# A change to a kernel

A Trainium2 kernel in raw Bass. Each change is traced through the code before it is run; then its result is given, and at the end why.

## The inputs

From the reference program:

~~~python
kernel_name = 'mk_decoder_postln_d2_seqx_r8_c4d401'
~~~

The reference program's inputs, by name, type and shape:

~~~text
x: float32 [16, 128, 128]
ctx_1024: float32 [16, 128, 128]
L0_attn_past_states: float32 [2, 1, 256, 128]
L0_attn_Wq: float32 [128, 128]
L0_attn_bq: float32 [128]
L0_attn_Wk: float32 [128, 128]
L0_attn_bk: float32 [128]
L0_attn_Wv: float32 [128, 128]
L0_attn_bv: float32 [128]
L0_attn_Wo: float32 [128, 128]
L0_attn_bo: float32 [128]
L0_attn_Wrq: float32 [128, 128]
L0_attn_brq: float32 [128]
L0_attn_Wrk: float32 [128, 128]
L0_attn_brk: float32 [128]
L0_attn_Wrv: float32 [128, 128]
L0_attn_brv: float32 [128]
L0_attn_Wg: float32 [256, 128]
L0_attn_bg: float32 [128]
L0_xattn_Wq: float32 [128, 128]
L0_xattn_bq: float32 [128]
L0_xattn_Wk: float32 [128, 128]
L0_xattn_bk: float32 [128]
L0_xattn_Wv: float32 [128, 128]
L0_xattn_bv: float32 [128]
L0_xattn_Wo: float32 [128, 128]
L0_xattn_bo: float32 [128]
L0_ffn_centroids: float32 [16, 128]
L0_ffn_expert_biases: float32 [16]
L0_ffn_Wr: float32 [16, 128, 128]
L0_ffn_br: float32 [16, 128]
L0_ffn_Ws: float32 [2, 128, 128]
L0_ffn_bs: float32 [2, 128]
L1_attn_g: float32 [1]
L1_attn_uv_w: float32 [640, 128]
L1_attn_gamma: float32 [2, 128]
L1_attn_beta: float32 [2, 128]
L1_attn_w_rel: float32 [255]
L1_attn_o_w: float32 [128, 256]
L1_attn_res_scale: float32 [128]
L1_xattn_Wq: float32 [128, 128]
L1_xattn_Wk: float32 [128, 128]
L1_xattn_Wv: float32 [128, 128]
L1_ffn_Wg: float32 [8, 128]
L1_ffn_ln_scale: float32 [8, 128]
L1_ffn_ln_bias: float32 [8, 128]
L1_ffn_W1: float32 [8, 128, 32]
L1_ffn_b1: float32 [8, 32]
L1_ffn_W2: float32 [8, 32, 128]
L1_ffn_b2: float32 [8, 128]
~~~

## The kernel

This version passes the check below. Parts that the changes do not touch are left out, as marked.

~~~python
from contextlib import ExitStack
import numpy as np
import concourse.bass as bass
from concourse import mybir
F32 = mybir.dt.float32
BF16 = mybir.dt.bfloat16
ALU = mybir.AluOpType
ACT = mybir.ActivationFunctionType
AX_X = mybir.AxisListType.X
P = 128
B = 16
NH, HD = 16, 8
NJ = NH // 2
SLOTS = 6
ROWS = SLOTS * 2 * HD
# ... lines 16 to 19 left out
NE = 16
HEAD_SCALE = float(np.float32(1.0) / np.sqrt(np.float32(HD)))
# ... lines 22 to 25 left out
def has(i, back):
    return not isinstance(i, int) or i >= back
def cap(v, most=B):
    return min(v, most) if isinstance(v, int) else v
def pipelined(eng, stages):
    deepest = max(lag for lag, _ in stages)
    peel = deepest + 2 + deepest % 2
    def step(n, parity):
        for lag, stage in stages:
            i = n - lag
            if not isinstance(i, int) or 0 <= i < B:
                stage(i, (parity - lag) % 2)
    for n in range(min(peel, B)):
        step(n, n)
    if peel < B:
        with eng.Fori(peel // 2, B // 2) as half:
            step(half * 2, 0)
            step(half * 2 + 1, 1)
    for n in range(B, B + deepest):
        step(n, n)
# ... lines 46 to 65 left out
    def after(self, name, count):
        return self[name], self.counted[name] + count
class Chip:
    pass
def declare(nc, ctx):
    c = Chip()
    c.nc = nc
    def sb(name, shape, dt=F32):
        return ctx.enter_context(nc.sbuf_tensor(name, shape, dt))
# ... lines 75 to 130 left out
    c.head_mask = sb("head_mask", [P, 2])
# ... lines 132 to 138 left out
    c.out_T = sb("out_T", [P, B * P])
    c.rq = sb("rq", [P, B, P])
    c.shared = sb("shared", [P, (NJ * B * P + NH * NP_PAST * S_PAST) // 2])
    n_q = NJ * B * P // 2
    c.rQT = c.shared[:, 0:n_q].bitcast(BF16).rearrange("p (j t) -> p j t", j=NJ)
# ... lines 144 to 149 left out
    c.rest = sb("rest", [P, 2, 2 * P])
    c.parts = sb("parts", [P, 2, 2, NJ, ROWS], BF16)
    c.QT = sb("QT", [P, 2, NJ, P], BF16)
    c.KT = sb("KT", [P, 2, NH, P], BF16)
# ... lines 154 to 157 left out
    c.recip = sb("recip", [P, 2, NH])
    c.ctx = sb("ctx", [P, 2, P])
# ... lines 160 to 189 left out
    c.u2 = late([P, 2, 2, P])
    c.v2 = late([P, 2, 2 * P])
    c.turned = late([P, 2, 2, P])
    c.turned2 = late([P, 2, 2, P])
    c.rope = late([P, 2, 2, P])
    c.biased = late([P, 2, P])
    c.kern = late([P, 2, P])
    c.h = late([P, 2, 2, P])
    c.qkv1 = late([P, 2, 3 * P])
    c.probs1 = late([P, 2, P])
    c.probs1_T = late([P, 2, P])
    c.small = late([P, 2, 4])
    c.choice = late([P, 3 * 8])
    c.mask = sb("mask", [P, 2, P], BF16)
    c.mask_T = late([P, 2, P], BF16)
    c.hid = late([P, 2, 2, P])
    c.masked = late([P, 2, 2, P])
    c.banks = ctx.enter_context(nc.psum_tensor("banks", [P, 8, 512], F32))
    c.misc = c.banks[:, 0, :]
    c.ctx_bank = c.banks[:, 1, :]
    c.max_banks = [c.banks[:, 2, :], c.banks[:, 3, :]]
    c.score_banks = [c.banks[:, 4, :], c.banks[:, 5, :]]
    c.score_pairs = [c.banks[:, 4:6, :].rearrange("p a b -> p (a b)"), c.banks[:, 6:8, :].rearrange("p a b -> p (a b)")]
    c.turn_bank = c.banks[:, 6, :]
    c.proj_bank = c.banks[:, 7, :]
    c.sem = s = Signals(lambda name: ctx.enter_context(nc.semaphore(name)))
    s.own("load_", "weights")
    s.own("set_", "memset bias")
    s.own("past_", "proj k v hi rest mid lo turned kt")
    s.own("self_", "x0 x1")
    s.own("cross_", "x0 x1")
    s.own("one_", "kv0 kv1")
    s.own("rq_", "hi rest mid lo turned qt")
    s.own("rec_", "maxprod max negmax max_turned max_rows score exp pv ctx o_turned recip norm ctx_sum "
                  "ctx_turned ctx_t out_pair gate_prod tanh gate diff mixed mix out_turned y stats")
    s.own("prep_", "a b c d")
    s.own("tables_", "gau")
# ... lines 227 to 235 stand in the diff
                 "out stats"),
        ("one_", "x_norm keep x_turned x_t proj qkv score max bias probs recip turned probs_t pv out stats"),
        ("top_", "x_norm keep x_turned x_t logits_prod logits choice*4 mask turned mask_t rows hidden gelu masked "
                 "out_prod out stats"),
    ])
    s.share([("ln%d_" % n, "var=7 std=1 rstd=1 scale2=1 aux=7 aux_std=1" if n == 3 else
              "var=7 std=1 rstd=1 scale2=1 aux=6 aux_std=1" if n == 5 else
              "var=7 std=1 rstd=1 scale2=0 aux=0 aux_std=0") for n in range(1, 7)])
    return c
Q_HI, Q_MID, Q_LO = slice(2, 5), slice(1, 6, 4), slice(0, 1)
K_HI, K_MID, K_LO = slice(0, 3), slice(3, 6, 2), slice(4, 5)
def slots(parts, which):
    return parts.rearrange("p j (s w) -> p j s w", s=SLOTS)[:, :, which, :]
def spread(x, n):
    return x.rearrange("p (j w) -> p j w", j=NJ).unsqueeze(2).broadcast_to([P, NJ, n, 2 * HD])
def pairs(x):
    return x.rearrange("p (j w) -> p j w", j=NJ)
def one_slot(parts, which):
    return parts.rearrange("p j (s w) -> p j s w", s=SLOTS)[:, :, which, :]
def lags(ph):
    return (1, 2, 3, 4) if ph == "cross_" else (0, 1, 2, 3)
def attention_pe(c, pe, ph):
    nc, s = c.nc, c.sem
    cross = ph == "cross_"
    A, Bs, C, D = lags(ph)
    misc_read = "out" if cross else "rq"
    def project(i, u):
        pe.wait_ge(*s.after(ph + "x%d" % u, (i - u) * 8 + 16))
        if cross:
            pe.wait_ge(*s.after(ph + "x_t", i + 1))
            nc.tensor.matmul(c.proj_bank[:, P:3 * P], c.kv_T[:, u, :], c.w_xkv[:, :], start=True, stop=True)
            nc.tensor.matmul(c.proj_bank[:, 0:P], c.x_T[:, u, :], c.w_xq[:, :],
                             start=True, stop=True).then_inc(s[ph + "proj"], 1)
            return
        if has(i, 1):
            pe.wait_ge(*s.after(ph + "v", i))
        nc.tensor.matmul(c.proj_bank[:, 0:3 * P], c.x_T[:, u, :], c.w_qkv[:, :],
                         start=True, stop=True).then_inc(s[ph + "proj"], 1)
    def turn_x(i, u):
        pe.wait_ge(*s.after(ph + "x_norm", i + 1))
        if has(i, 1):
            pe.wait_ge(*s.after(ph + "v", i))
        nc.tensor.transpose(c.proj_bank[:, 3 * P:4 * P], c.x_n[:, u, :], c.ident_f[:, :]).then_inc(s[ph + "x_turned"], 1)
    def turn_q(i, u):
# ... lines 280 to 285 stand in the diff
        last.then_inc(s[ph + "q_turned"], 1)
    def turn_k(i, u):
        pe.wait_ge(*s.after(ph + "qt", i + 1))
        for j in range(NJ):
            last = nc.tensor.transpose(c.turn_bank.bitcast(BF16)[0:ROWS, j * P:(j + 1) * P],
                                       c.parts[:, u, 1, j, :], c.ident_b[:, :])
        last.then_inc(s[ph + "k_turned"], 1)
    def max_scores(k):
        def stage(i, u):
# ... lines 295 to 300 stand in the diff
                last = nc.tensor.matmul(c.max_banks[k % 2][:, (j % 2) * PAIR:(j % 2 + 1) * PAIR],
                                        c.QT[0:ROWS, u, j, :], c.KT[0:ROWS, u, 2 * j:2 * j + 2, :],
                                        start=True, stop=True)
            last.then_inc(s[ph + "maxprod"], 1)
        return stage
    def turn_max(i, u):
        pe.wait_ge(*s.after(ph + "max", i * 4 + 4))
        if has(i, 2):
            pe.wait_ge(*s.after(ph + misc_read, i - 1))
        nc.tensor.transpose(c.misc.bitcast(BF16)[ROWS:P, 0:P], c.negmax[:, u, :], c.ident_b[:, :])\
            .then_inc(s[ph + "max_turned"], 1)
    def scores(k):
        def stage(i, u):
            if k == 0:
                pe.wait_ge(*s.after(ph + "max_rows", i + 1))
            if k >= 2 or has(i, 1):
                pe.wait_ge(*s.after(ph + "exp", i * 4 + (k - 1)))
            for q in range(4):
                h = 4 * k + q
                last = nc.tensor.matmul(c.score_banks[k % 2][:, q * P:(q + 1) * P], c.KT[:, u, h, :],
                                        c.QT[:, u, h // 2, :], start=True, stop=True)
            last.then_inc(s[ph + "score"], 1)
        return stage
    def values(k):
        def stage(i, u):
            pe.wait_ge(*s.after(ph + "exp", i * 4 + k + 1))
            if k == 0 and has(i, 1):
                pe.wait_ge(*s.after(ph + "ctx", i))
            for q in range(4):
                last = nc.tensor.matmul(c.ctx_bank[HV * q:HV * (q + 1), k * P:(k + 1) * P],
                                        c.V[:, u, 4 * k + q, :], c.probs[:, k, q * P:(q + 1) * P],
                                        start=True, stop=True)
            last.then_inc(s[ph + "pv"], 1)
        return stage
    def turn_ctx(i, u):
        pe.wait_ge(*s.after(ph + "ctx", i + 1))
        pe.wait_ge(*s.after(ph + "max_rows", cap(i + 2)))
        if has(i, 1):
            pe.wait_ge(*s.after(ph + misc_read, i))
        for g in range(4):
            last = nc.tensor.transpose(c.misc[:, g * P:(g + 1) * P], c.o_T[:, u, g * P:(g + 1) * P],
                                       c.ident_f[:, :])
        last.then_inc(s[ph + "o_turned"], 1)
    def turn_norm(i, u):
        pe.wait_ge(*s.after(ph + "norm", i + 1))
        nc.tensor.transpose(c.misc[:, 0:P], c.ctx[:, u, :], c.ident_f[:, :]).then_inc(s[ph + "ctx_turned"], 1)
    def project_out(i, u):
        pe.wait_ge(*s.after(ph + "ctx_t", i + 1))
        if cross:
            nc.tensor.matmul(c.misc[:, 0:P], c.ctx_T[:, u, :], c.w_xo[:, :],
                             start=True, stop=True).then_inc(s[ph + "out_T"], 1)
            return
        nc.tensor.matmul(c.misc[:, 0:P], c.w_o[:, :], c.ctx_T[:, u, :],
                         start=True, stop=True).then_inc(s[ph + "out_T"], 1)
    def project_rq(i, u):
        pe.wait_ge(*s.after(ph + "out", i + 1))
# ... lines 357 to 367 stand in the diff
    A, Bs, C, D = lags(ph)
    def high(i, u):
        act.wait_ge(*s.after(ph + "qk", i + 1))
        if has(i, 2):
            act.wait_ge(*s.after(ph + "k_turned", i - 1))
        nc.scalar.copy(slots(c.parts[:, u, 0], Q_HI), spread(c.qk[:, u, 0:P], 3))
        nc.scalar.copy(slots(c.parts[:, u, 1], K_HI), spread(c.qk[:, u, P:2 * P], 3)).then_inc(s[ph + "hi"], 1)
    def middle(i, u):
        act.wait_ge(*s.after(ph + "rest", i + 1))
        nc.scalar.copy(slots(c.parts[:, u, 0], Q_MID), spread(c.rest[:, u, 0:P], 2))
        nc.scalar.copy(slots(c.parts[:, u, 1], K_MID), spread(c.rest[:, u, P:2 * P], 2)).then_inc(s[ph + "mid"], 1)
    def exp(k):
        def stage(i, u):
            act.wait_ge(*s.after(ph + "score", i * 4 + k + 1))
            if has(i, 1):
                act.wait_ge(*s.after(ph + "pv", i * 4 + (k - 3)))
            nc.scalar.activation(c.probs[:, k, 0:4 * P], c.score_banks[k % 2], ACT.Exp,
                                 scale=HEAD_SCALE).then_inc(s[ph + "exp"], 1)
        return stage
    def copy_q(i, u):
        act.wait_ge(*s.after(ph + "q_turned", i + 1))
        if has(i, 2):
# ... lines 390 to 395 stand in the diff
            act.wait_ge(*s.after(ph + "o_turned", i - 1))
        nc.scalar.copy(c.o_T[:, u, :], c.ctx_bank).then_inc(s[ph + "ctx"], 1)
    def copy_norm(i, u):
        act.wait_ge(*s.after(ph + "ctx_turned", i + 1))
        if has(i, 2):
            act.wait_ge(*s.after(ph + "out_T", i - 1))
        nc.scalar.copy(c.ctx_T[:, u, :], c.misc[:, 0:P]).then_inc(s[ph + "ctx_t"], 1)
    def copy_out(i, u):
        act.wait_ge(*s.after(ph + "out_T", i + 1))
        if has(i, 2):
            act.wait_ge(*s.after(ph + "rq_proj", i - 1))
            act.wait_ge(*s.after(ph + "keep", i - 1))
        nc.scalar.activation(c.out_Ts[:, u, :], c.misc[:, 0:P], ACT.Identity, bias=c.b_o[:, 0:1])\
            .then_inc(s[ph + "out"], 1)
    def copy_x(i, u):
        act.wait_ge(*s.after(ph + "x_turned", i + 1))
        if has(i, 2):
# ... lines 413 to 419 stand in the diff
    cross = ph == "cross_"
    A, Bs, C, D = lags(ph)
    bias = c.b_xqkv if cross else c.b_qkv
    def add_bias(i, u):
        dve.wait_ge(*s.after(ph + "proj", i + 1))
        if has(i, 2):
            dve.wait_ge(*s.after(ph + "hi", i - 1))
        nc.vector.tensor_tensor(c.qk[:, u, :], c.proj_bank[:, 0:2 * P], bias[:, 0:2 * P], ALU.add)\
            .then_inc(s[ph + "qk"], 1)
    def add_v_bias(i, u):
        if has(i, 2):
            dve.wait_ge(*s.after(ph + "pv", i * 4 - 4))
        nc.vector.tensor_tensor(c.V[:, u, :, 0:HD], c.proj_bank[:, 2 * P:3 * P].rearrange("p (h d) -> p h d", h=NH),
                                bias[:, 2 * P:3 * P].rearrange("p (h d) -> p h d", h=NH), ALU.add)\
            .then_inc(s[ph + "v"], 1)
    def rest(i, u):
        dve.wait_ge(*s.after(ph + "hi", i + 1))
        if has(i, 2):
            dve.wait_ge(*s.after(ph + "mid", i - 1))
        both = c.parts[:, u].rearrange("p g j (s w) -> p (g j) s w", s=SLOTS)[:, :, 2, :]
        nc.vector.tensor_tensor(c.rest[:, u].rearrange("p (j w) -> p j w", w=2 * HD),
                                c.qk[:, u].rearrange("p (j w) -> p j w", w=2 * HD), both, ALU.subtract)\
            .then_inc(s[ph + "rest"], 1)
    def low(i, u):
        dve.wait_ge(*s.after(ph + "mid", i + 1))
        nc.vector.tensor_tensor(one_slot(c.parts[:, u, 0], 0), pairs(c.rest[:, u, 0:P]),
# ... lines 446 to 458 stand in the diff
            dve.wait_ge(*s.after(ph + "maxprod", i * 4 + k + 1))
            if k == 0 and has(i, 2):
                dve.wait_ge(*s.after(ph + "max_turned", i - 1))
            nc.vector.tensor_reduce(c.negmax[:, u, 4 * k:4 * k + 4],
                                    c.max_banks[k % 2].rearrange("p (h t) -> p h t", h=4), AX_X, ALU.max,
                                    negate=True).then_inc(s[ph + "max"], 1)
        return stage
    def max_rows(i, u):
        dve.wait_ge(*s.after(ph + "max_turned", i + 1))
        if has(i, 2):
            dve.wait_ge(*s.after(ph + "score", i * 4 - 4))
        nc.vector.tensor_copy(c.QT[ROWS:P, u], c.misc.bitcast(BF16)[ROWS:P, 0:P].unsqueeze(1)
                              .broadcast_to([P - ROWS, NJ, P])).then_inc(s[ph + "max_rows"], 1)
    def normalise(i, u):
        dve.wait_ge(*s.after(ph + "o_turned", i + 1))
        turned = c.misc.rearrange("p (h v) -> p h v", h=NH)
        nc.vector.reciprocal(c.recip[:, u, :], turned[:, :, HD]).then_inc(s[ph + "recip"], 1)
        dve.wait_ge(*s.after(ph + "recip", i + 1))
        if has(i, 2):
            dve.wait_ge(*s.after(ph + "ctx_turned", i - 1))
        nc.vector.scalar_tensor_tensor(c.ctx[:, u, :].rearrange("p (h d) -> p h d", h=NH), turned[:, :, 0:HD],
                                       2.0 if cross else 1.0,
                                       c.recip[:, u, :].unsqueeze(2).broadcast_to([P, NH, HD]), ALU.mult, ALU.mult)\
            .then_inc(s[ph + "norm"], 1)
    def add_rq_bias(i, u):
        dve.wait_ge(*s.after(ph + "rq_proj", i + 1))
        nc.vector.tensor_tensor(c.rq[:, at(i), :].rearrange("p a d -> p (a d)"), c.misc[:, 0:P], c.b_rq[:, :],
                                ALU.add).then_inc(s[ph + "rq"], 1)
    def norm_x(i, u):
        if has(i, 2):
            dve.wait_ge(*s.after(ph + "x_turned", i - 1))
            dve.wait_ge(*s.after(ph + "keep", i - 1))
        nc.vector.tensor_scalar(c.x_n[:, u, :], c.Y[:, at(i), :].rearrange("p a d -> p (a d)"),
                                c.mean[:, at(i)], c.rstd[:, at(i)], ALU.subtract, ALU.mult)\
            .then_inc(s[ph + "x_norm"], 1)
    def add_out(i, u):
        dve.wait_ge(*s.after(ph + "out_T", i + 1))
        dve.wait_ge(*s.after(ph + "keep", i + 1))
        y = c.Y[:, at(i), :].rearrange("p a d -> p (a d)")
        nc.vector.tensor_tensor(y, c.misc[:, 0:P], y, ALU.add).then_inc(s[ph + "out"], 1)
    def statistics(i, u):
        dve.wait_ge(*s.after(ph + "out", i + 1))
        nc.vector.bn_stats(c.ln_raw[:, at(i), :].rearrange("p a q -> p (a q)"),
# ... lines 502 to 514 stand in the diff
        pool.wait_ge(*s.after(ph + "x_norm", i + 1))
        pool.tensor_tensor(c.Y[:, at(i), :].rearrange("p a d -> p (a d)"), c.x_n[:, u, :], c.b_xo[:, :], ALU.add)\
            .then_inc(s[ph + "keep"], 1)
    def keep(i, u):
        pool.wait_ge(*s.after(ph + "out", i + 1))
        pool.tensor_copy(c.out_T[:, bass.ds(i * P, P)], c.out_Ts[:, u, :]).then_inc(s[ph + "keep"], 1)
    pipelined(pool, [(0, residual) if ph == "cross_" else (3, keep)])
def attention_sp(c, sp, ph, x_T, dst):
    s = c.sem
    def load(i, u):
        if has(i, 2):
            sp.wait_ge(*s.after(ph + "proj", i - 1))
        sp.dma_start(dst[:, u, :], x_T[at(i)].rearrange("a p t -> p (a t)")).then_inc(s[ph + src + "%d" % u], 16)
    src = "kv" if ph == "one_" else "x"
    pipelined(sp, [(0, load)])
N_PAST = NP_PAST * S_PAST // P
def past_keys_pe(c, pe):
    nc, s = c.nc, c.sem
    pe.wait_ge(*s.after("load_weights", c.n_weights * 16))
    for t in range(N_PAST):
        if t:
            pe.wait_ge(*s.after("past_v", t))
        nc.tensor.matmul(c.proj_bank[:, 0:2 * P], c.past_T[:, t * P:(t + 1) * P], c.w_rkv[:, :],
                         start=True, stop=True).then_inc(s["past_proj"], 1)
        pe.wait_ge(*s.after("past_lo", t + 1))
        if t:
            pe.wait_ge(*s.after("past_kt", t))
        for j in range(NJ):
            last = nc.tensor.transpose(c.turn_bank.bitcast(BF16)[0:ROWS, j * P:(j + 1) * P],
                                       c.parts[:, 0, 1, j, :], c.ident_b[:, :])
        last.then_inc(s["past_turned"], 1)
def past_keys_act(c, act):
    nc, s = c.nc, c.sem
    for t in range(N_PAST):
        act.wait_ge(*s.after("past_k", t + 1))
        if t:
            act.wait_ge(*s.after("past_turned", t))
        nc.scalar.copy(slots(c.parts[:, 0, 1], K_HI), spread(c.qk[:, 0, P:2 * P], 3)).then_inc(s["past_hi"], 1)
        act.wait_ge(*s.after("past_rest", t + 1))
        nc.scalar.copy(slots(c.parts[:, 0, 1], K_MID), spread(c.rest[:, 0, P:2 * P], 2)).then_inc(s["past_mid"], 1)
def past_keys_dve(c, dve):
# ... lines 556 to 561 left out
    for t in range(N_PAST):
# ... lines 563 to 569 left out
        nc.vector.tensor_tensor(pairs(c.rest[:, 0, P:2 * P]), pairs(c.qk[:, 0, P:2 * P]),
                                one_slot(c.parts[:, 0, 1], 2), ALU.subtract).then_inc(s["past_rest"], 1)
        dve.wait_ge(*s.after("past_mid", t + 1))
        nc.vector.tensor_tensor(one_slot(c.parts[:, 0, 1], 4), pairs(c.rest[:, 0, P:2 * P]),
                                one_slot(c.parts[:, 0, 1], 5), ALU.subtract).then_inc(s["past_lo"], 1)
        dve.wait_ge(*s.after("past_turned", t + 1))
        src = c.turn_bank.bitcast(BF16)[0:ROWS, :].rearrange("p (j t) -> p j t", j=NJ)
        dst = c.rKT[0:ROWS, :, t * P:(t + 1) * P].rearrange("p (j two) t -> p two j t", two=2)
        nc.vector.tensor_scalar(dst[:, 0], src, c.head_mask[0:ROWS, 0:1], None, ALU.mult)
        nc.vector.tensor_scalar(dst[:, 1], src, c.head_mask[0:ROWS, 1:2], None, ALU.mult).then_inc(s["past_kt"], 1)
def rq_parts(c, i, u):
    return c.parts[:, u, 0]
def past_queries_pe(c, pe):
    nc, s = c.nc, c.sem
    def turn(i, u):
# ... lines 585 to 587 left out
        bank = (c.turn_bank, c.proj_bank)[u].bitcast(BF16)
        for j in range(NJ):
            last = nc.tensor.transpose(bank[0:ROWS, j * P:(j + 1) * P], c.parts[:, u, 0, j, :], c.ident_b[:, :])
        last.then_inc(s["rq_turned"], 1)
    pe.wait_ge(*s.after("self_rq", B))
    pipelined(pe, [(1, turn)])
def past_queries_act(c, act):
    nc, s = c.nc, c.sem
    act.wait_ge(*s.after("self_k_turned", B))
    def high(i, u):
# ... lines 598 to 600 left out
        nc.scalar.copy(slots(c.parts[:, u, 0], Q_HI),
                       spread(c.rq[:, at(i), :].rearrange("p a d -> p (a d)"), 3)).then_inc(s["rq_hi"], 1)
    def middle(i, u):
        act.wait_ge(*s.after("rq_rest", i + 1))
        nc.scalar.copy(slots(c.parts[:, u, 0], Q_MID), spread(c.rest[:, u, 0:P], 2)).then_inc(s["rq_mid"], 1)
    pipelined(act, [(0, high), (0, middle)])
def past_queries_dve(c, dve):
    nc, s = c.nc, c.sem
    def rest(i, u):
        dve.wait_ge(*s.after("rq_hi", i + 1))
        nc.vector.tensor_tensor(pairs(c.rest[:, u, 0:P]), c.rq[:, at(i), :].rearrange("p a (j w) -> p (a j) w", j=NJ),
                                one_slot(c.parts[:, u, 0], 2), ALU.subtract).then_inc(s["rq_rest"], 1)
    def low(i, u):
        dve.wait_ge(*s.after("rq_mid", i + 1))
        nc.vector.tensor_tensor(one_slot(c.parts[:, u, 0], 0), pairs(c.rest[:, u, 0:P]),
                                one_slot(c.parts[:, u, 0], 5), ALU.subtract).then_inc(s["rq_lo"], 1)
    def copy(i, u):
        dve.wait_ge(*s.after("rq_turned", i + 1))
        bank = (c.turn_bank, c.proj_bank)[u].bitcast(BF16)
        nc.vector.tensor_copy(c.rQT[0:ROWS, :, bass.ds(i * P, P)],
                              bank[0:ROWS, :].rearrange("p (j t) -> p j t", j=NJ)).then_inc(s["rq_qt"], 1)
    pipelined(dve, [(0, rest), (1, copy), (0, low)])
# ... lines 623 to 633 left out
def past_attention_pe(c, pe):
    nc, s = c.nc, c.sem
    def max_scores(m, h):
        for v in range(2):
            if has_pair(m, -1) or h > 0:
                pe.wait_ge(*s.after("rec_max", m * 32 + (2 * h - 1 + v)))
            nc.tensor.matmul(c.max_banks[v], c.rQT[0:ROWS, h // 2, bass.ds(m * PAIR + v * P, P)],
                             c.rKT[0:ROWS, h, :], start=True, stop=True).then_inc(s["rec_maxprod"], 1)
    def turn_max(m):
        pe.wait_ge(*s.after("rec_negmax", m + 1))
        for v in range(2):
            last = nc.tensor.transpose(c.misc.bitcast(BF16)[ROWS:P, v * P:(v + 1) * P], c.negmax_next[:, v, :],
                                       c.ident_b[:, :])
        last.then_inc(s["rec_max_turned"], 1)
    def scores(n, k):
        g, t = k // 4, k % 4
        if k == 0:
            pe.wait_ge(*s.after("rec_max_rows", n + 1))
        if k >= 2 or has_pair(n, -1):
            pe.wait_ge(*s.after("rec_exp", n * 16 + (k - 1)))
        for q in range(4):
            h = 4 * g + q
            last = nc.tensor.matmul(c.score_pairs[k % 2][:, q * PAIR:(q + 1) * PAIR],
                                    c.rKT[:, h, t * P:(t + 1) * P], c.rQT[:, h // 2, bass.ds(n * PAIR, PAIR)],
                                    start=True, stop=True)
        last.then_inc(s["rec_score"], 1)
    def values(n, k):
        g, t = k // 4, k % 4
        past, half = t // 2, t % 2
        pe.wait_ge(*s.after("rec_exp", n * 16 + (k + 1)))
        if t == 0 and (g > 0 or has_pair(n, -1)):
            pe.wait_ge(*s.after("rec_ctx", n * 4 + g))
        for q in range(4):
            last = nc.tensor.matmul(c.ctx_bank[HV * q:HV * (q + 1), past * PAIR:(past + 1) * PAIR],
                                    c.rV[:, t, 4 * g + q, :], c.probs[:, k % 4, q * PAIR:(q + 1) * PAIR],
                                    start=(half == 0), stop=(half == 1))
        last.then_inc(s["rec_pv"], 1)
    def turn_ctx(n, g):
# ... lines 672 to 683 left out
    def gate_product(n):
        pe.wait_ge(*s.after("rec_ctx_t", n + 1))
        nc.tensor.matmul(c.misc[:, 0:PAIR], c.w_g[:, 0, :], c.out_T[:, bass.ds(n * PAIR, PAIR)],
# ... lines 687 to 694 left out
    def body(n):
        for k in range(16):
            scores(n, k)
            if k > 0:
                values(n, k - 1)
            elif has_pair(n, -1):
                values(n - 1, 15)
            h, ahead = max_step(k)
            if has_pair(n, ahead):
                max_scores(n + ahead, h)
            before = has_pair(n, -1)
            if k == 2 and before:
                pe.wait_ge(*s.after("rec_norm", n * 4 - 1))
                turn_ctx(n - 1, 3)
            if k == 4 and before:
                turn_sum(n - 1)
            if k == 6:
                if before:
                    pe.wait_ge(*s.after("rec_ctx_t", n))
                turn_ctx(n, 0)
# ... lines 715 to 717 left out
            if k == 10:
# ... lines 719 to 721 left out
                turn_ctx(n, 1)
# ... lines 723 to 725 left out
            if k == 13 and has_pair(n, 1):
# ... lines 727 to 729 left out
                turn_max(n + 1)
            if k == 14:
# ... lines 732 to 736 left out
                turn_ctx(n, 2)
    pe.wait_ge(*s.after("rq_qt", B))
    pe.wait_ge(*s.after("past_kt", N_PAST))
    for h in range(NH):
        max_scores(0, h)
    for h in range(LEAD):
        max_scores(1, h)
    turn_max(0)
    over_pairs(pe, body)
    n = NPAIR - 1
    values(n, 15)
    pe.wait_ge(*s.after("rec_norm", n * 4 + 3))
    turn_ctx(n, 3)
# ... lines 750 to 753 left out
def past_attention_act(c, act):
    nc, s = c.nc, c.sem
    def exp(n, k):
        act.wait_ge(*s.after("rec_score", n * 16 + (k + 1)))
        if k >= 4 or has_pair(n, -1):
            act.wait_ge(*s.after("rec_pv", n * 16 + (k - 3)))
        nc.scalar.activation(c.probs[:, k % 4, :], c.score_pairs[k % 2], ACT.Exp, scale=HEAD_SCALE)\
            .then_inc(s["rec_exp"], 1)
# ... lines 762 to 766 left out
    def max_rows(m):
        act.wait_ge(*s.after("rec_max_turned", m + 1))
        nc.scalar.copy(c.rQT[ROWS:P, :, bass.ds(m * PAIR, PAIR)],
                       c.misc.bitcast(BF16)[ROWS:P, 0:PAIR].unsqueeze(1).broadcast_to([P - ROWS, NJ, PAIR]))\
# ... lines 771 to 777 left out
    def tanh(n):
# ... lines 779 to 782 left out
        nc.scalar.activation(c.gate_t[:, :], c.misc[:, 0:PAIR], ACT.Tanh, bias=c.b_g_half[:, 0:1], scale=0.5)\
            .then_inc(s["rec_tanh"], 1)
        act.wait_ge(*s.after("rec_tanh", n + 1))
        nc.scalar.activation(c.gate[:, :], c.gate_t[:, :], ACT.Copy, bias=0.5, scale=0.5).then_inc(s["rec_gate"], 1)
    def body(n):
        for k in range(16):
            exp(n, k)
# ... lines 790 to 797 left out
            if k == 13 and has_pair(n, 1):
                max_rows(n + 1)
    max_rows(0)
# ... lines 801 to 805 left out
def past_attention_dve(c, dve):
    nc, s = c.nc, c.sem
    def maximum(m, h):
        if h == 0 and has_pair(m, -1):
            dve.wait_ge(*s.after("rec_negmax", m))
        for v in range(2):
            dve.wait_ge(*s.after("rec_maxprod", m * 32 + (2 * h + v + 1)))
            out = c.negmax[:, v, h:h + NH + 1:NH]
            nc.vector.tensor_reduce(out, c.max_banks[v].rearrange("p (a t) -> p a t", a=NP_PAST), AX_X, ALU.max,
                                    negate=True).then_inc(s["rec_max"], 1)
# ... lines 816 to 820 left out
    def normalise(n, g):
        dve.wait_ge(*s.after("rec_o_turned", n * 4 + (g + 1)))
        turned = c.misc.rearrange("p (q v) -> p q v", v=HV)
        nc.vector.reciprocal(c.recip[:, 0, :], turned[:, :, HD]).then_inc(s["rec_recip"], 1)
# ... lines 825 to 827 left out
        nc.vector.tensor_tensor(c.o8[:, :, :, :].rearrange("p v a (q d) -> p (v a q) d", d=HD), turned[:, :, 0:HD],
                                c.recip[:, 0, :].unsqueeze(2).broadcast_to([P, NH, HD]), ALU.mult)\
# ... lines 830 to 835 left out
    def statistics(n):
# ... lines 837 to 841 left out
    def body(n):
        for k in range(16):
            h, ahead = max_step(k)
            if has_pair(n, ahead):
                if h == 0:
                    hand_over(n + ahead - 1)
                maximum(n + ahead, h)
# ... lines 849 to 851 left out
            if k == 2 and before:
                normalise(n - 1, 3)
            if k in (6, 10, 14):
                normalise(n, k // 4 - 1)
            if k == 12 and before:
                add_residual(n - 1)
            if k == 14 and before:
                statistics(n - 1)
    for h in range(NH):
        maximum(0, h)
    hand_over(0)
    for h in range(LEAD):
        maximum(1, h)
    over_pairs(dve, body)
    n = NPAIR - 1
    normalise(n, 3)
    add_residual(n)
    statistics(n)
def past_attention_pool(c, pool):
# ... lines 871 to 877 left out
    def mix(n):
        if has_pair(n, -1):
            pool.wait_ge(*s.after("rec_mix", n))
        pool.tensor_copy(c.out_pair[:, :], c.out_T[:, bass.ds(n * PAIR, PAIR)]).then_inc(s["rec_out_pair"], 1)
# ... lines 882 to 907 left out
def front_dve(c, dve, ph, scaled):
    nc, s = c.nc, c.sem
    def norm_x(i, u):
        if has(i, 2):
            dve.wait_ge(*s.after(ph + "x_turned", i - 1))
            dve.wait_ge(*s.after(ph + "keep", i - 1))
# ... lines 914 to 918 left out
        ins.then_inc(s[ph + "x_norm"], 1)
    return norm_x
def front_pe(c, pe, ph, scaled):
    nc, s = c.nc, c.sem
    def turn_x(i, u):
        pe.wait_ge(*s.after(ph + "x_norm", i + 1))
        if has(i, 1):
            pe.wait_ge(*s.after(ph + "x_t", i))
        x = c.x_s if scaled else c.x_n
        nc.tensor.transpose(c.banks[:, 7, 0:P], x[:, u, :], c.ident_f[:, :]).then_inc(s[ph + "x_turned"], 1)
    return turn_x
def front_act(c, act, ph, last_use):
    nc, s = c.nc, c.sem
    def copy_x(i, u):
        act.wait_ge(*s.after(ph + "x_turned", i + 1))
        if has(i, 2):
            act.wait_ge(*s.after(ph + last_use, i - 1))
        nc.scalar.copy(c.x_T[:, u, :], c.banks[:, 7, 0:P]).then_inc(s[ph + "x_t"], 1)
    return copy_x
def statistics_stage(c, dve, ph):
    nc, s = c.nc, c.sem
    def statistics(i, u):
        dve.wait_ge(*s.after(ph + "out", i + 1))
        nc.vector.bn_stats(flat(c.ln_raw[:, at(i), :]), flat(c.Y[:, at(i), :])).then_inc(s[ph + "stats"], 1)
    return statistics
# ... lines 944 to 948 left out
def route_pe(c, pe):
# ... lines 950 to 961 left out
    pipelined(pe, [(1, logits), (0, front_pe(c, pe, "moe_", False))])
    pe.wait_ge(*s.after("moe_gate", GATE_STEPS))
    pipelined(pe, [(0, turn_gates)])
def route_act(c, act):
    nc, s = c.nc, c.sem
    def keep_x(i, u):
        act.wait_ge(*s.after("moe_x_turned", i + 1))
        nc.scalar.copy(c.out_T[:, bass.ds(i * P, P)], c.banks[:, 7, 0:P])
    pipelined(act, [(0, keep_x), (0, front_act(c, act, "moe_", "logits_prod"))])
    act.wait_ge(*s.after("moe_shifted", 1))
    nc.scalar.activation(c.route[:, 1], c.route[:, 0], ACT.Exp).then_inc(s["moe_exp"], 1)
def route_dve(c, dve):
    nc, s = c.nc, c.sem
    def add_bias(i, u):
# ... lines 976 to 979 left out
    pipelined(dve, [(1, add_bias), (0, front_dve(c, dve, "moe_", False))])
# ... lines 981 to 1009 left out
    high, middle, low = (c.gate_parts[:, :, n * NE:(n + 1) * NE] for n in range(3))
    step(nc.vector.tensor_copy(high, c.route[:, 4]))
    step(nc.vector.tensor_tensor(c.route[:, 5], c.route[:, 4], high, ALU.subtract))
    step(nc.vector.tensor_copy(middle, c.route[:, 5]))
    step(nc.vector.tensor_tensor(low, c.route[:, 5], middle, ALU.subtract))
# ... lines 1015 to 1019 left out
    pipelined(dve, [(0, copy_gates)])
def route_pool(c, pool):
    s = c.sem
    def keep(i, u):
# ... lines 1024 to 1026 left out
    pipelined(pool, [(0, keep)])
# ... lines 1028 to 1031 left out
def experts_pe(c, pe):
    nc, s = c.nc, c.sem
    def body(q):
# ... lines 1035 to 1044 left out
        nc.tensor.matmul(c.banks[:, 1, :], c.w_shared[:, :], c.out_T[:, bass.ds(q * GROUP, GROUP)],
# ... lines 1046 to 1073 left out
def experts_dve(c, dve):
    nc, s = c.nc, c.sem
    def body(q):
        for e in range(NE):
# ... lines 1078 to 1080 left out
            nc.vector.tensor_tensor(c.scaled[:, e % RING, :], c.banks[:, 2 + e % RING, :],
                                    c.out_T[:, bass.ds(q * GROUP, GROUP)], ALU.mult).then_inc(s["moe_scaled"], 1)
# ... lines 1083 to 1093 left out
def gau_pe(c, pe):
    nc, s = c.nc, c.sem
    def project(i, u):
# ... lines 1097 to 1127 left out
    pipelined(pe, [(4, output), (3, average), (2, product), (1, project), (0, front_pe(c, pe, "gau_", True))])
def gau_act(c, act):
# ... lines 1130 to 1141 left out
    pipelined(act, [(1, silu), (0, front_act(c, act, "gau_", "proj"))])
def gau_dve(c, dve):
# ... lines 1144 to 1177 left out
    def add_out(i, u):
# ... lines 1179 to 1184 left out
    pipelined(dve, [(4, add_out), (3, gate), (2, kernel_matrix), (1, turn), (4, statistics_stage(c, dve, "gau_")),
                    (0, front_dve(c, dve, "gau_", True))])
def gau_pool(c, pool):
    s = c.sem
    def keep(i, u):
# ... lines 1190 to 1198 left out
    pipelined(pool, [(1, turn2), (0, keep)])
# ... lines 1200 to 1217 left out
def one_head_pe(c, pe):
    nc, s = c.nc, c.sem
    def project(i, u):
# ... lines 1221 to 1228 left out
    def scores(i, u):
        pe.wait_ge(*s.after("one_qkv", i + 1))
        if has(i, 1):
            pe.wait_ge(*s.after("one_probs", i))
        nc.tensor.matmul(c.banks[:, 5, 0:P], c.qkv1[:, u, 0:P], c.qkv1[:, u, P:2 * P], start=True, stop=True)\
            .then_inc(s["one_score"], 1)
# ... lines 1235 to 1239 left out
    def values(i, u):
        pe.wait_ge(*s.after("one_probs_t", i + 1))
        if has(i, 1):
            pe.wait_ge(*s.after("one_out", i))
        nc.tensor.matmul(c.banks[:, 3, 0:P], c.probs1_T[:, u, :], c.qkv1[:, u, 2 * P:3 * P], start=True, stop=True)\
            .then_inc(s["one_pv"], 1)
    pipelined(pe, [(3, values), (2, scores), (1, project), (2, turn_probs), (0, front_pe(c, pe, "one_", False))])
def one_head_act(c, act):
# ... lines 1248 to 1253 left out
    def exp(i, u):
        act.wait_ge(*s.after("one_bias", i + 1))
        if has(i, 2):
            act.wait_ge(*s.after("one_turned", i - 1))
            act.wait_ge(*s.after("one_recip", i - 1))
        nc.scalar.activation(c.probs1[:, u, :], c.banks[:, 5, 0:P], ACT.Exp, bias=c.small[:, u, 1:2], scale=ONE_SCALE,
                             accum_out=c.small[:, u, 2:3]).then_inc(s["one_probs"], 1)
    pipelined(act, [(2, exp), (1, copy_qkv), (0, front_act(c, act, "one_", "proj"))])
def one_head_dve(c, dve):
    nc, s = c.nc, c.sem
    def maximum(i, u):
        dve.wait_ge(*s.after("one_score", i + 1))
        if has(i, 2):
            dve.wait_ge(*s.after("one_bias", i - 1))
        nc.vector.tensor_reduce(c.small[:, u, 0:1], c.banks[:, 5, 0:P], AX_X, ALU.max, negate=True)\
            .then_inc(s["one_max"], 1)
        dve.wait_ge(*s.after("one_max", i + 1))
        if has(i, 2):
            dve.wait_ge(*s.after("one_probs", i - 1))
        nc.vector.tensor_scalar(c.small[:, u, 1:2], c.small[:, u, 0:1], ONE_SCALE, None, ALU.mult)\
            .then_inc(s["one_bias"], 1)
# ... lines 1275 to 1283 left out
    def add_out(i, u):
# ... lines 1285 to 1290 left out
    pipelined(dve, [(3, add_out), (2, maximum), (3, statistics_stage(c, dve, "one_")),
                    (0, front_dve(c, dve, "one_", False)), (2, copy_probs)])
def keep_pool(c, pool, ph):
    s = c.sem
    def keep(i, u):
        pool.wait_ge(*s.after(ph + "x_norm", i + 1))
        pool.tensor_copy(flat(c.Y[:, at(i), :]), c.x_n[:, u, :]).then_inc(s[ph + "keep"], 1)
    pipelined(pool, [(0, keep)])
NX, HX = 8, 32
def top1_pe(c, pe):
# ... lines 1301 to 1336 left out
    pipelined(pe, [(3, output), (2, mask_rows), (1, hidden), (0, front_pe(c, pe, "top_", True)), (1, turn_mask)])
def top1_act(c, act):
# ... lines 1339 to 1347 left out
    pipelined(act, [(1, gelu), (0, front_act(c, act, "top_", "hidden"))])
def top1_dve(c, dve):
# ... lines 1350 to 1384 left out
    def add_out(i, u):
# ... lines 1386 to 1390 left out
    pipelined(dve, [(3, add_out), (2, mask_hidden), (3, statistics_stage(c, dve, "top_")), (1, choose),
                    (0, front_dve(c, dve, "top_", True)), (1, copy_mask)])
def split_parts(nc, dve, sem, count, src, parts, tmp):
    nc.vector.tensor_copy(parts[0], src).then_inc(sem, 1)
    dve.wait_ge(sem, count + 1)
    nc.vector.tensor_tensor(tmp, src, parts[0], ALU.subtract).then_inc(sem, 1)
# ... lines 1397 to 1421 left out
def ln_dve(c, dve, ph, ready, count, then=None):
# ... lines 1423 to 1453 left out
    again(nc.vector.tensor_scalar(d, d, 0.0 if then == "norm" else LN_EPS, 0.0, ALU.add, ALU.max))
    dve.wait_ge(*s.after(ph + "aux_std", 1))
    again(nc.vector.tensor_scalar(d, var2, LN_EPS if then == "norm" else 0.0, None, ALU.max))
    again(nc.vector.reciprocal(a, d))
    if then == "norm":
        again(nc.vector.tensor_tensor(a, a, c.g_all[:, :], ALU.mult))
    nc.vector.tensor_tensor(c.scale2[:, :], a, c.rstd[:, :], ALU.mult).then_inc(s[ph + "scale2"], 1)
def ln_act(c, act, ph, then=None):
# ... lines 1462 to 1480 left out
def program(nc, a, out):
    with ExitStack() as ctx:
        c = declare(nc, ctx)
# ... lines 1484 to 1486 left out
(c.w_cent, "w_cent"),
# ... lines 1488 to 1512 left out
                   (c.past_T, "past_T"), (c.ident_f, "ident_f"), (c.ident_b, "ident_b"), (c.head_mask, "head_mask")]
        c.n_weights = len(weights) + 4
        block = ctx.enter_context(nc.Block())
        s = c.sem
        @block.sync
        def _(sp):
            for dst, name in weights:
                sp.dma_start(dst[tuple(slice(None) for _ in dst.shape)], a[name]).then_inc(s["load_weights"], 16)
            for u in range(2):
                sp.dma_start(c.KT[ROWS:P, u], a["head_rows"]).then_inc(s["load_weights"], 16)
            sp.dma_start(c.rKT[ROWS:P], a["past_rows"]).then_inc(s["load_weights"], 16)
# ... lines 1524 to 1550 left out
        def _(act):
# ... lines 1552 to 1559 left out
            if UPTO >= 3:
                route_act(c, act)
                experts_act(c, act)
                ln_act(c, act, "ln3_", "norm")
# ... lines 1564 to 1573 left out
        def _(dve):
# ... lines 1575 to 1584 left out
            if UPTO >= 3:
                route_dve(c, dve)
                experts_dve(c, dve)
                ln_dve(c, dve, "ln3_", "moe_stats", NGROUP, "norm")
# ... lines 1589 to 1620 left out
def kernel(**inputs):
# ... lines 1622 to 1629 left out
    head_rows = np.zeros((P - ROWS, NH, P), ml_dtypes.bfloat16)
    head_rows[head, head, :] = 1
    past_rows = np.zeros((P - ROWS, NH, NP_PAST, S_PAST), ml_dtypes.bfloat16)
# ... lines 1633 to 1645 left out
    host = {
# ... lines 1647 to 1694 left out
        "head_mask": np.stack([(row // HD) % 2 == 0, (row // HD) % 2 == 1], axis=1).astype(np.float32),
        "head_rows": head_rows,
        "past_rows": past_rows.reshape(P - ROWS, NH, NP_PAST * S_PAST),
# ... lines 1698 to 1708 left out
~~~

## The check

Each version is built for the chip and then run in the instruction-level simulator with its race detector on. The run must end, and the outputs must be finite and agree with the reference within bounds. A version can fail by a data race, a semaphore race, a deadlock, NaN or inf, wrong values, a read of memory that it has not written, or a refusal by the build. The simulator fills memory that was never written with NaN and refuses most reads of bytes that still belong to an earlier tile.

## Change 1, to the kernel above

~~~diff
--- before.py
+++ after.py
@@ -227,9 +227,9 @@
     s.own("store_", "norm out")
     s.share([
         ("self_", "proj qk v hi rest mid lo q_turned k_turned qt kt maxprod*4 max*4 max_turned max_rows score*4 exp*4 "
-                  "pv*4 ctx o_turned recip norm ctx_turned ctx_t out out_T keep rq_proj rq"),
+                  "pv*4 ctx o_turned recip norm ctx_turned ctx_t out out_T keep kt_even rq_proj rq"),
         ("cross_", "proj qk v hi rest mid lo q_turned k_turned qt kt maxprod*4 max*4 max_turned max_rows score*4 "
-                   "exp*4 pv*4 ctx o_turned recip norm ctx_turned ctx_t out out_T keep x_norm x_turned x_t stats"),
+                   "exp*4 pv*4 ctx o_turned recip norm ctx_turned ctx_t out out_T keep kt_even x_norm x_turned x_t stats"),
         ("moe_", "x_norm keep x_turned x_t logits_prod logits gate=%d shifted=1 exp=1 gates_turned gates_t "
                  "gate_rows*4 scaled*4 prod*4 out_t=4 out_turned=4 out=4 stats=4" % GATE_STEPS),
         ("gau_", "x_norm keep x_turned x_t proj base silu turn turn2 half rope qk biased kernel av h out_prod "
@@ -280,6 +280,7 @@
         pe.wait_ge(*s.after(ph + "lo", i + 1))
         if has(i, 1):
             pe.wait_ge(*s.after(ph + "kt", i))
+            pe.wait_ge(*s.after(ph + "kt_even", i))
         for j in range(NJ):
             last = nc.tensor.transpose(c.turn_bank.bitcast(BF16)[0:ROWS, j * P:(j + 1) * P],
                                        c.parts[:, u, 0, j, :], c.ident_b[:, :])
@@ -295,6 +296,7 @@
             if k == 0:
                 pe.wait_ge(*s.after(ph + "qt", i + 1))
                 pe.wait_ge(*s.after(ph + "kt", i + 1))
+                pe.wait_ge(*s.after(ph + "kt_even", i + 1))
             if k >= 2 or has(i, 1):
                 pe.wait_ge(*s.after(ph + "max", i * 4 + (k - 1)))
             for j in (2 * k, 2 * k + 1):
@@ -357,11 +359,10 @@
         nc.tensor.matmul(c.misc[:, 0:P], c.out_Ts[:, u, :], c.w_rq[:, :],
                          start=True, stop=True).then_inc(s[ph + "rq_proj"], 1)
     pipelined(pe, ([(A, turn_x)] if cross else []) +
-              [(Bs, turn_q), (A, project), (Bs, turn_k), (D, turn_ctx), (C, scores(0)), (C, scores(1)),
+              [(Bs, turn_q), (A, project), (C, turn_max), (Bs, turn_k), (D, turn_ctx), (C, scores(0)), (C, scores(1)),
                (D, turn_norm), (Bs, max_scores(0)), (Bs, max_scores(1)), (C, values(0)), (C, scores(2)),
                (D, project_out), (C, values(1)), (C, scores(3)), (Bs, max_scores(2)), (C, values(2)),
-               (Bs, max_scores(3))] + ([] if cross else [(D, project_rq)]) +
-              [(C, values(3)), (Bs, turn_max)])
+               (Bs, max_scores(3))] + ([] if cross else [(D, project_rq)]) + [(C, values(3))])
 def attention_act(c, act, ph):
     nc, s = c.nc, c.sem
     cross = ph == "cross_"
@@ -390,6 +391,13 @@
             act.wait_ge(*s.after(ph + "score", i * 4 - 4))
         nc.scalar.copy(c.QT[0:ROWS, u], c.turn_bank.bitcast(BF16)[0:ROWS, :]
                        .rearrange("p (j t) -> p j t", j=NJ)).then_inc(s[ph + "qt"], 1)
+    def copy_k_even(i, u):
+        act.wait_ge(*s.after(ph + "k_turned", i + 1))
+        if has(i, 2):
+            act.wait_ge(*s.after(ph + "score", i * 4 - 4))
+        dst = c.KT[0:ROWS, u].rearrange("p (j two) t -> p two j t", two=2)
+        nc.scalar.activation(dst[:, 0], c.turn_bank.bitcast(BF16)[0:ROWS, :].rearrange("p (j t) -> p j t", j=NJ),
+                             ACT.Copy, scale=c.head_mask[0:ROWS, 0:1]).then_inc(s[ph + "kt_even"], 1)
     def copy_ctx(i, u):
         act.wait_ge(*s.after(ph + "pv", i * 4 + 4))
         if has(i, 2):
@@ -413,7 +421,7 @@
             act.wait_ge(*s.after(ph + "proj", i - 1))
         nc.scalar.copy(c.x_T[:, u, :], c.proj_bank[:, 3 * P:4 * P]).then_inc(s[ph + "x_t"], 1)
     pipelined(act, ([(A, copy_x)] if cross else []) +
-              [(Bs, copy_q), (A, high), (C, exp(0)), (C, exp(1)), (D, copy_norm), (A, middle), (C, exp(2))] +
+              [(Bs, copy_q), (Bs, copy_k_even), (A, high), (C, exp(0)), (C, exp(1)), (D, copy_norm), (A, middle), (C, exp(2))] +
               ([] if cross else [(D, copy_out)]) + [(C, exp(3)), (C, copy_ctx)])
 def attention_dve(c, dve, ph):
     nc, s = c.nc, c.sem
@@ -446,13 +454,12 @@
                                 one_slot(c.parts[:, u, 0], 5), ALU.subtract)
         nc.vector.tensor_tensor(one_slot(c.parts[:, u, 1], 4), pairs(c.rest[:, u, P:2 * P]),
                                 one_slot(c.parts[:, u, 1], 5), ALU.subtract).then_inc(s[ph + "lo"], 1)
-    def copy_k(i, u):
+    def copy_k_odd(i, u):
         dve.wait_ge(*s.after(ph + "k_turned", i + 1))
         if has(i, 2):
             dve.wait_ge(*s.after(ph + "score", i * 4 - 4))
         src = c.turn_bank.bitcast(BF16)[0:ROWS, :].rearrange("p (j t) -> p j t", j=NJ)
         dst = c.KT[0:ROWS, u].rearrange("p (j two) t -> p two j t", two=2)
-        nc.vector.tensor_scalar(dst[:, 0], src, c.head_mask[0:ROWS, 0:1], None, ALU.mult)
         nc.vector.tensor_scalar(dst[:, 1], src, c.head_mask[0:ROWS, 1:2], None, ALU.mult).then_inc(s[ph + "kt"], 1)
     def maximum(k):
         def stage(i, u):
@@ -502,13 +509,13 @@
                            c.Y[:, at(i), :].rearrange("p a d -> p (a d)")).then_inc(s[ph + "stats"], 1)
     if cross:
         dve.wait_ge(*s.after("ln1_rstd", 1))
-        pipelined(dve, [(C, max_rows), (Bs, add_v_bias), (A, add_bias), (D, normalise), (Bs, copy_k),
-                        (A, rest), (Bs, maximum(0)), (Bs, maximum(1)), (A, low), (D, add_out), (0, norm_x),
-                        (Bs, maximum(2)), (Bs, maximum(3)), (D, statistics)])
+        pipelined(dve, [(A, add_bias), (C, max_rows), (Bs, copy_k_odd), (D, normalise),
+                        (A, rest), (Bs, maximum(0)), (Bs, maximum(1)), (A, low), (D, add_out),
+                        (Bs, maximum(2)), (0, norm_x), (Bs, maximum(3)), (A, add_v_bias), (D, statistics)])
         return
-    pipelined(dve, [(C, max_rows), (Bs, add_v_bias), (A, add_bias), (D, normalise), (Bs, copy_k),
+    pipelined(dve, [(A, add_bias), (C, max_rows), (Bs, copy_k_odd), (D, normalise),
                     (A, rest), (Bs, maximum(0)), (Bs, maximum(1)), (A, low), (Bs, maximum(2)), (Bs, maximum(3)),
-                    (D, add_rq_bias)])
+                    (D, add_rq_bias), (A, add_v_bias)])
 def attention_pool(c, pool, ph):
     s = c.sem
     def residual(i, u):
~~~

### Trace

**Step 1. Hunks in order.**
- Signals: `kt_even` joins the `self_` and `cross_` lists after `keep`, with the default count.
- `turn_q` and `max_scores(0)` gain `kt_even` waits.
- PE list: `turn_max` moves from the end of a step at lag Bs to early in a step at lag C (bank 0).
- ACT: `copy_k_even` reads `turn_bank` (bank 6, partitions 0 to 95) and writes `KT` even heads, scaled by `head_mask`.
- DVE: `copy_k` becomes `copy_k_odd`, odd heads only, signalling `kt`.
- DVE lists: `add_bias` goes first, `add_v_bias` moves from Bs to the end at lag A, and cross `norm_x` moves behind `maximum(2)`.

**Step 2. Semaphore names and counts.** In both lists `kt_even` takes index 27, after `keep` at 26. The later pairs shift together: `rq_proj` still shares with `x_norm`, and `rq` with `x_turned`. ACT is the only incrementer of `kt_even` in both phases, once per item, and `after(..., i + 1)` reaches 16 for item 15. The body of `share` is left out, but the printed lists keep the pairing. One more semaphore is no visible pressure.

**Step 3. Does the later `turn_max` break bank 0 or block?** Self lags are 0, 1, 2, 3. At step n, `turn_max(n-2)` waits `max` for item n-2, produced in step n-1, and `rq >= n-3`, which covers item n-4, read in step n-1. Then `turn_ctx(n-3)` waits `max_rows >= n-1`, which covers item n-2, whose transpose is just ahead on the PE queue.

First trips: `turn_max(0)` is in step 2 and `turn_max(1)` in step 3 with no `rq` wait. Could it overwrite rows that `max_rows(0)` is reading? `scores(0)` of item 0 in step 2 already waited `max_rows >= 1`, so no.

Last trip: `turn_max(15)` in step 17, `turn_ctx(15)` in step 18 with `cap` giving 16. Cross has every lag one larger and uses `out` in place of `rq`; at step n the wait `out >= n-4` covers item n-5, finished in step n-1. Bank 0 holds up.

**Step 4. `add_v_bias` at lag A.** It has no `proj` wait of its own. `add_bias(i)` stands earlier in the same DVE step and waits `proj >= i+1`, so the bank is filled.

Overwriting `V[u]`: the wait `pv >= 4i-4` covers item i-2. At self step n=5 it needs 16, meaning items 0 to 3, and item 3's `values(3)` is the last PE stage of step 5. Does that stage need anything behind `add_v_bias` on DVE? It waits `exp(3)`, and `project_rq` ahead of it waits `out` from ACT. Neither does.

The next `project(6)` waits `v >= 6`, met by this stage. In cross, `turn_x(i)` waits `v >= i`, and `project` follows through `x_t`.

Reading V: for item 15 no later `project` exists. `scores(0)` waits `max_rows >= 16`; DVE issues `max_rows(15)` two steps after `add_v_bias(15)`, and the Trainium skill on PSUM says the VectorE queue is strict FIFO. `values(15)` follows through `exp`. This is ordered.

**Step 5. A cycle inside one self step n?** PE: `turn_q(n-1)` needs `lo` from step n-1; `project(n)` needs `v`; `turn_max`; `turn_k` needs `qt` from ACT's first stage; `turn_ctx` needs `max_rows`, DVE's second stage. DVE's first stage needs `proj` from PE's second. `copy_k_odd` and `copy_k_even` need `turn_k`. `high(n)` needs `qk`, then `rest` needs `hi`. `normalise` needs `turn_ctx`, and `turn_norm` needs `norm`. `max_scores(0)` needs both `kt` signals, already behind their engines.

`low` needs `middle`, behind `copy_norm`, which needs `turn_norm`. `maximum(2)` after `low` needs `max_scores(2)`, which needs `maximum(0)`. All edges point forward. In cross, `norm_x(n)` needs `x_turned` and `keep` for item n-2, both issued by step n-1. `turn_x(n-1)` needs `norm_x(n-1)`. No cycle shows.

**Step 6. The new ACT operand and the KT bytes.** Source and destination are [96, 8, 128]; the scale is a [96, 1] fp32 pointer, which the ScalarE skill page allows. The factors are 1 and 0, so bf16 values survive. `head_mask` is loaded before PE passes its weights wait, and `k_turned` follows that PE work.

Even and odd destinations are disjoint heads. Old readers of `KT[u]` belong to item i-2, and `score >= 4i-4` covers them on both engines. New readers are behind `kt >= i+1` and `kt_even >= i+1` in `max_scores(0)`, and `scores` come later on PE. The destination is sound.

**Step 7. The source, bank 6.** `copy_k_even` waits
`act.wait_ge(*s.after(ph + "k_turned", i + 1))`
and `copy_k_odd` waits
`dve.wait_ge(*s.after(ph + "k_turned", i + 1))`.
Does anything else separate the two reads? Both `score` waits are alike and concern older items.

Item 0, self step 1: PE ends `turn_k(0)` and sets `k_turned` to 1. ACT is past `copy_q(0)`, since `turn_k` waited `qt`, so it stands at `copy_k_even(0)`. DVE has `add_bias(1)` ahead, fed by `project(1)`, which PE issued before `turn_k(0)`; then `copy_k_odd(0)` needs only `k_turned`. ACT does not wait `kt`, nor DVE `kt_even`. Each reads 8 × 128 bf16 elements per partition, the whole 2 KiB bank on quadrants 0 to 2.

Item 4, step 5: ACT again stands at `copy_k_even(4)`. DVE has `max_rows(3)` first, which needs `turn_max(3)`, issued before `turn_k(4)`. One increment again releases both reads. Item 15 in step 16 is the same, and cross repeats it.

The Trainium skill's PSUM page says two engines on one bank and quadrant at once raise `PSUM_COLLISION`, a ScalarE read with a VectorE read included, and the readers mostly get wrong data. Before the change both halves ran on DVE in succession. The waits in `turn_q` protect the bank against the next PE write only, and do not order the two readers.

**Step 8. Other shared banks.** Bank 7: `copy_x` is separated from the bias reads by the `v` wait in `turn_x` and the `x_t` wait in `project`. Bank 0 was settled in step 3. Bank 6 against PE: `turn_k` waits `qt`, and `turn_q` waits both `kt` counts. Only the pair of step 7 is loose.

**Step 9. Weighing.** Signal counts, stage order, V reuse and the KT halves come out ordered. The one fault is the pair of unordered reads of `turn_bank` by ACT and DVE, released by the same `k_turned` increment from item 0 on. It should be met first in the self phase as a PSUM bank conflict. The remaining doubt is whether the detector counts a pair of reads; if it does not, the values would come out right and the version would pass.

Verdict before the run: it fails with a data race (chance of passing: 35 in 100).

### Result

The version failed with a data race.

~~~text
PsumBankConflict: PSUM bank conflict (core 0): Activation READ(banks) and the earlier DVE READ(banks) both use PSUM bank 6, partitions 0-31, and nothing orders them: the earlier instruction is DVE instruction #57 and engine Activation is only synchronized with DVE instructions through #55.
Prior Instruction I-5713 : DVE TensorScalarPtr wait:S[self_k_turned]>=1 out=[dt.bfloat16@KT_set+128:[[4096, 96], [256, 8], [1, 128]]] in=[dt.bfloat16@banks_set+6144:[[8192, 96], [1, 1024]], dt.float32@head_mask_set+1:[[2, 96], [1, 1]]] op0=AluOpType.mult reverse0=False op1=AluOpType.bypass reverse1=False apply_transpose=False is_tensor_scalar_addr=False is_scalar_tensor_tensor=False is_tensor_tensor_scan=False negate_second_output=False  update:S[self_kt]++1
Current Instruction I-4269 : ACT Activation wait:S[self_k_turned]>=1 out=[dt.bfloat16@KT_set:[[4096, 96], [256, 8], [1, 128]]] in=[dt.bfloat16@banks_set+6144:[[8192, 96], [1, 1024]], 0, dt.float32@head_mask_set:[[2, 96], [1, 1]], 0] func=ActivationFunctionType.Copy  update:S[self_kt_even]++1
~~~

## Trying a fix

Step 7 found this fault. The message's Activation READ is `copy_k_even(0)`, waiting only `self_k_turned>=1`; DVE #57 is `copy_k_odd(0)` with the same wait, while Activation knows DVE only through #55. A repair must order these bank 6 reads: `copy_k_odd` can wait `kt_even`, in both phases.

~~~diff
--- before.py
+++ after.py
@@ -457,4 +457,5 @@
     def copy_k_odd(i, u):
         dve.wait_ge(*s.after(ph + "k_turned", i + 1))
+        dve.wait_ge(*s.after(ph + "kt_even", i + 1))
         if has(i, 2):
             dve.wait_ge(*s.after(ph + "score", i * 4 - 4))
~~~

ACT's even read now completes before DVE's odd read, in `self_` and `cross_`, and both `kt` counts still guard the next PE write. `copy_k_even(i)` needs only `k_turned(i)`, older scores and earlier ACT stages, none of which needs `copy_k_odd(i)` or anything behind it, so no cycle appears. `kt_even` keeps one incrementer and its count. The remaining risk is a fault hidden by the early stop, in the moved `turn_max`, `norm_x` or `add_v_bias`, or in left-out code. Chance of passing: 86 in 100.

The patched version passed the check.

The run confirms that the added `kt_even` wait closes the bank conflict, and that the moved stages pass together with it in the simulator; the patched version was not run on a chip. It cures the fault and keeps the whole change. What it gives up is the overlap of the two K reads, which one bank and quadrant cannot allow. The patched line serves both phases, and no run tested a moved stage alone.

## Why change 1 failed

The deciding rule, in the Trainium skill's PSUM page and the message alike, is that two engines on one bank and quadrant must be ordered, reads against reads included. Disjoint destinations in `KT` play no part. Before the change both reads stood on DVE in one queue, which protected the bank. A chip would be harmed where the reads overlap: the page reports `PSUM_COLLISION` and mostly wrong data for the readers.

The trace in hindsight. Step 7 decided it and names the reported pair at item 0. One detail there is loose: for item 4 in step 5, "DVE has `max_rows(3)` first" holds only in that it stands ahead of `copy_k_odd(4)`. The changed list begins with `(A, add_bias)`, so `add_bias(5)` stands ahead of both; the finding stands. Step 1 is inexact where it puts `add_v_bias` at the end: in the cross list `statistics` still stands behind it. Step 1 also omits that `copy_k_odd` now stands ahead of `normalise`. The result settles step 9's doubt: the checker does count a pair of reads. The patched version keeps the moved `turn_max`, `add_bias` and `add_v_bias`, so its pass agrees with steps 3 to 5. Step 2 leaned on the left-out body of `share`.

To carry over. When part of the work on a PSUM bank moves to another engine, check that something orders the two engines' accesses to that bank and quadrant, reads against reads included; disjoint destinations and one shared producer semaphore do not.
